# A change to a kernel

A Trainium2 kernel in raw Bass. Each change is traced through the code before it is run; then its result is given, and at the end why.

## The inputs

The reference program's inputs, by name, type and shape:

~~~text
L0_attn_u: float32 [2, 2048, 512]
L0_attn_in_proj_w: float32 [512, 2192]
L0_attn_conv_weight: float32 [4, 1024]
L0_attn_conv_bias: float32 [1024]
L0_attn_A_log: float32 [16]
L0_attn_dt_bias: float32 [16]
L0_attn_D_param: float32 [16]
L0_attn_norm_scale: float32 [1024]
L0_attn_out_proj_w: float32 [1024, 512]
L0_ffn_SU_ug: float32 [512]
L0_ffn_SU_dp: float32 [2048]
L0_ffn_Wscale_ug: float32 [4096]
L0_ffn_Wscale_dp: float32 [512]
L0_ffn_W_up: float32 [2048, 512]
L0_ffn_W_gate: float32 [2048, 512]
L0_ffn_W_down: float32 [512, 2048]
~~~

## The kernel

This version passes the check below. Parts that the changes do not touch are left out, as marked.

~~~python
import concourse.bass as bass
from concourse import mybir
from contextlib import ExitStack
F32 = mybir.dt.float32
F16 = mybir.dt.float16
BF16 = mybir.dt.bfloat16
I32 = mybir.dt.int32
AX_X = mybir.AxisListType.X
ALU = mybir.AluOpType
ACT = mybir.ActivationFunctionType
P = 128
BATCH, SEQ, DM = 2, 2048, 512
DI, NS, NH, HD, TAPS = 1024, 64, 16, 64, 4
DPROJ = 2 * DI + 2 * NS + NH
FF = 2048
TB = 256
NT = TB // P
NBLK = SEQ // TB
NBLOCKS = BATCH * NBLK
KD = DM // P
CX = DI // P
KF = FF // P
BC0 = 2 * DI
NBC = 2 * NS + NH
LN_EPS, RMS_EPS = 1e-5, 1e-6
LA_MIN = -1000.0
RSQRT_SEED = float(0x5F3759DF - (1 << 22) + (1 << 30))
PEAK = 2.0 ** 15
XN_SCALE = 2.0 ** 11
H_SCALE = PEAK / DM
Y_SCALE = PEAK / 1024
H_UNDO = 0.5 * H_SCALE / (PEAK * XN_SCALE) ** 2
WI_GROUPS = [((0, DI), 0), ((DI, DI), 2), ((BC0, 2 * NS), 4), ((BC0 + 2 * NS, NH), 5)]
TIMELINE = """
# ... lines 35 to 40 left out
F6 D4 dec03 vw01 int01 st00
F7 D5 itr01 st01 ssq0 dq10 dq11
F8 D6 dec10 z00
F9 D7 z01 dec11 vw10
F10 D8 int10 yt00 yt01
F11 D9 itr10 O0 st10 dq12 dq13
F12 D10 dec12 dec13 vw11 ln
F13 D11 int11 itr11 st11 ssq1
z10 F14 D12 z11
F15 D13 xt0 xt1 yt10 D14 yt11 D15 O1 fin
""".split()
PREPARATION = {-1: "sq0 ba0 bb0", 0: "nq0", 1: "nb0", 2: "nq1", 3: "nb1 nq2", 4: "nb2 nq3", 5: "nb3 nq4", 6: "nb4 nq5", 7: "nb5 ws wi0",
               8: "dsc0 wi1", 9: "dsc1", 10: "dsc2 wi2", 11: "dsc3", 12: "wi3", 14: "dsq0", 15: "dsq1", 16: "dsq2", 17: "dsq3",
               18: "dx0", 19: "dx1", 20: "dx2", 21: "dx3", 28: "pk",
               33: "wo0", 34: "wo1", 35: "wo2", 36: "wo3", 37: "wo4", 38: "wo5", 39: "wo6", 40: "wo7"}
RING_READER = {"bc": "dve", "xp": "act", "qk": "act", "cs": "act", "G": "dve", "vt": "act", "dec": "act",
               "int": "dve", "itr": "dve", "st": "dve", "z": "dve", "yt": "dve", "xt": "dve"}
BANKS = 4
def kind(step):
    return step.rstrip("0123456789")
def index(step):
    return [int(c) for c in step[len(kind(step)):]]
RING = [s for s in TIMELINE if kind(s) in RING_READER]
NR = len(RING)
NR_ACT = sum(RING_READER[kind(s)] == "act" for s in RING)
NR_DVE = NR - NR_ACT
def filled(step):
    return RING.index(step) + 1
def emptied(step):
    who = RING_READER[kind(step)]
    return sum(RING_READER[kind(s)] == who for s in RING[:RING.index(step) + 1])
def before(step):
    n = RING.index(step)
    if n >= BANKS:
        return RING[n - BANKS], 0
    return [s for m, s in enumerate(RING) if m % BANKS == n][-1], 1
def program(nc, u, in_w, conv_w, conv_b, a_log, dt_bias, d_param, norm_scale, out_w,
# ... lines 78 to 81 left out
    gate_v = w_gate.rearrange("(g t p) k -> g p t k", t=4, p=P)
    down_v = w_down.rearrange("(t p) k -> p t k", p=P)
    GR = FF // DM
    ctx = ExitStack()
    with ctx:
        def sem(name):
            return ctx.enter_context(nc.semaphore(name))
        def sb(name, shape, dt=F32):
            return ctx.enter_context(nc.sbuf_tensor(name, shape, dt))
        banks = [ctx.enter_context(nc.psum_tensor(f"bank{n}", [P, 512], F32)) for n in range(8)]
        wi = sb("wi", [P, KD, 2, DPROJ], F16)
        wug = sb("wug", [P, KD, 2, 2 * FF], F16)
        wd = sb("wd", [P, KF, 2, DM], F16)
        wo = sb("wo", [P, CX, 2, DM], F16)
        conv = sb("conv", [P, (TAPS + 1) * CX])
        row3 = sb("row3", [P, 3, NH])
        ident = sb("ident", [P, P])
        upto = sb("upto", [P, P])
        after = sb("after", [P, P])
        ones = sb("ones", [P, P])
        upto16 = sb("upto16", [P, P], F16)
        after16 = sb("after16", [P, P], F16)
        gate_scale = sb("gate_scale", [P, KF])
        scal = sb("scal", [P, 5])
        S_BC, S_DT, S_Z, S_Y, S_OUT = (scal[:, n:n + 1] for n in range(5))
        WS_UG, WS_DP, SU_UG, SU_DP, NORM, CONVW, CONVB = 0, 32, 36, 40, 56, 64, 96
        vec_loaded, bcast_loaded, wi_loaded, wo_loaded, wo_early = (sem(n) for n in ("vec_loaded", "bcast_loaded", "wi_loaded", "wo_loaded", "wo_early"))
        down_loaded = sem("down_loaded")
        consts_made, cols_filled, cols_ready = sem("consts_made"), sem("cols_filled"), sem("cols_ready")
        had_ready, negexp_ready = sem("had_ready"), sem("negexp_ready")
        nat_loaded, nat_squared, half_done, mixed_done, mixed_used = (sem(n) for n in ("nat_loaded", "nat_squared", "half_done", "mixed_done", "mixed_used"))
        wt_filled, wt_copied, hw_filled, hw_high, hw_stored = (sem(n) for n in ("wt_filled", "wt_copied", "hw_filled", "hw_high", "hw_stored"))
        piece_squared, piece_summed, norms_filled, norms_taken = (sem(n) for n in ("piece_squared", "piece_summed", "norms_filled", "norms_taken"))
        wi_scales, wi_high, wi_split, down_squared, down_scaled, down_mixed, down_last = (sem(n) for n in ("wi_scales", "wi_high", "wi_split", "down_squared", "down_scaled", "down_mixed", "down_last"))
        peaks_ready, peaks_turned, peaks_diag, peaks_filled, all_scales, wo_high = (sem(n) for n in ("peaks_ready", "peaks_turned", "peaks_diag", "peaks_filled", "all_scales", "wo_high"))
        prepared = sem("prepared")
        with ExitStack() as prep:
            def tmp(name, shape, dt=F32):
                return prep.enter_context(nc.sbuf_tensor(name, shape, dt))
            big = tmp("big", [P, 4 * FF])
            down_nat = big[:, :].rearrange("p (t k) -> p t k", t=4)
            pair = tmp("pair", [P, 2, 4, DM])
            wo_nat = pair[:, :, :, :].rearrange("p s t n -> p (s t) n")
            wo32 = wo[:, :, :, :].rearrange("p a s n -> p (a s n)").bitcast(F32).rearrange("p (s t n) -> p s t n", s=2, t=4)
            nat, half = pair[:, 0, :, :], pair[:, 1, :, :]
            mixed = [wo32[:, n, :, :] for n in range(2)]
            down_mix = wd[:, :, :, :].rearrange("p a s n -> p (a s n)").bitcast(F32).rearrange("p (t k) -> p t k", t=4)
            zx_nat = [[wug[:, a, s, FF:2 * FF].bitcast(F32) for s in range(2)] for a in range(KD)]
            bc_nat = tmp("bc_nat", [P, KD, NBC])
            wi_flat = wi[:, :, :, :].rearrange("p a s n -> p (a s n)")
            wo_first = wi_flat[:, 0:2 * CX * DM].bitcast(F32).rearrange("p (a n) -> p a n", a=CX)
# ... lines 133 to 141 left out
            pw = tmp("pw", [P, 32])
            nat_scale = tmp("nat_scale", [P, 36])
            gu = tmp("gu", [P, KF])
            cmax = tmp("cmax", [P, 7])
# ... lines 146 to 151 left out
            UG_UNITS = 2 * GR * KD
            UNITS = UG_UNITS + KF
            def down_stage(stage):
                return (down_nat, down_mix) if stage % 2 == 0 else (down_mix, down_nat)
            def wi_src(a, col, w):
                if col >= BC0:
                    return bc_nat[:, a, col - BC0:col - BC0 + w]
                return zx_nat[a][col // DI][:, col % DI:col % DI + w]
            NORM_BLOCKS = [[(wo_first[:, a, :], cols[:, NORM + a:NORM + a + 1]) for a in range(CX)]]
            NORM_BLOCKS += [[(wi_src(a, c, w), 1.0) for a in range(KD)]
                            for c, w in [(c, 512) for c in range(0, BC0, 512)] + [(BC0, NBC)]]
            PIECE = [sum(len(b) for b in NORM_BLOCKS[:n]) for n in range(len(NORM_BLOCKS) + 1)]
            steps = {n: [] for n in range(-1, UNITS)}
            for n, what in PREPARATION.items():
                steps[n] += what.split()
            for g in range(1, 2 * GR):
                steps[max(4 * g - 6, -1)] += [f"sq{g}", f"ba{g}"]
                steps[max(4 * g - 5, 0)] += [f"bb{g}"]
            ORDER = steps[-1] + ["T0"]
            for n in range(UNITS):
                ORDER += ([f"T{n + 1}"] if n + 1 < UNITS else []) + [f"H{n}"] + steps[n]
            def parse(step):
                k = kind(step)
                return k, int(step[len(k):] or 0)
            block = ctx.enter_context(nc.Block())
            @block.sync
            def _(sp):
                def load_group(g):
                    sp.dma_start(nat, (up_v[g] if g < GR else gate_v[g - GR])).then_inc(nat_loaded, 16)
                for at, rows, src in ((WS_UG, 32, ws_ug), (WS_DP, 4, ws_dp), (SU_UG, 4, su_ug), (SU_DP, 16, su_dp), (NORM, 8, norm_scale), (CONVB, 8, conv_b)):
                    sp.dma_start(vec[at:at + rows, :], src.rearrange("(r p) -> r p", p=P)).then_inc(vec_loaded, 16)
                sp.dma_start(vec[CONVW:CONVW + 32, :], conv_w.rearrange("j (r p) -> (j r) p", p=P)).then_inc(vec_loaded, 16)
                for n, row in enumerate((dt_bias, a_log, d_param)):
                    sp.dma_start(brow[0:1, n * NH:(n + 1) * NH], row.rearrange("(a h) -> a h", a=1)).then_inc(bcast_loaded, 16)
                sp.dma_start(wo_first, out_w.rearrange("(a p) n -> p a n", p=P)).then_inc(wo_early, 16)
                for g in range(1, 2 * GR):
                    sp.wait_ge(nat_squared, g)
                    sp.wait_ge(half_done, g)
                    load_group(g)
                    if g == 1:
                        in_v = in_w.rearrange("(a p) n -> p a n", p=P)
                        for s in range(2):
                            sp.dma_start(wug[:, :, s, FF:2 * FF].bitcast(F32), in_v[:, :, s * DI:(s + 1) * DI]).then_inc(wi_loaded, 16)
                        sp.dma_start(bc_nat[:, :, :], in_v[:, :, BC0:DPROJ]).then_inc(wi_loaded, 16)
                    if g in (2, 3):
                        t = 2 * (g - 2)
                        sp.dma_start(down_nat[:, t:t + 2, :], down_v[:, t:t + 2, :]).then_inc(down_loaded, 16)
                sp.wait_ge(nat_squared, 2 * GR)
                sp.wait_ge(mixed_done, 2 * GR)
                sp.dma_start(wo_nat, out_w.rearrange("(a p) n -> p a n", p=P)).then_inc(wo_loaded, 16)
                sp.sem_inc(prepared, 1)
            @block.gpsimd
            def _(pool):
                pool.memset(ones[:, :], 1.0)
                pool.memset(ones16[:, :], 1.0)
                pool.memset(ident[:, :], 0.0)
                pool.iota(hi0, [[0, P]], base=0, channel_multiplier=1)
                pool.iota(hi1, [[1, P]], base=0, channel_multiplier=0).then_inc(consts_made, 1)
                pool.wait_ge(consts_made, 1)
                pool.affine_select(out=ident[:, :], in_=ident[:, :], compare_op=ALU.not_equal, fill=1.0,
                                   base=0, pattern=[[-1, P]], channel_multiplier=1)
                pool.affine_select(out=upto[:, :], in_=ones[:, :], compare_op=ALU.is_ge, fill=0.0,
                                   base=0, pattern=[[1, P]], channel_multiplier=-1)
                pool.affine_select(out=after[:, :], in_=ones[:, :], compare_op=ALU.is_gt, fill=0.0,
                                   base=0, pattern=[[-1, P]], channel_multiplier=1).then_inc(consts_made, 1)
                pool.wait_ge(consts_made, 2)
                pool.tensor_copy(upto16[:, :], upto[:, :])
                pool.tensor_copy(after16[:, :], after[:, :]).then_inc(consts_made, 1)
                pool.wait_ge(down_scaled, KD - 1)
                for stage in range(4):
                    if stage:
                        pool.wait_ge(down_mixed, stage)
                    if stage == 1:
                        pool.wait_ge(down_squared, KD - 1)
                    a, b = down_stage(stage)
                    va, vb = (x[:, 0:KD - 1, :].rearrange("p t (m c w) -> p (t m) c w", c=2, w=P << stage) for x in (a, b))
                    pool.tensor_tensor(vb[:, :, 0, :], va[:, :, 0, :], va[:, :, 1, :], ALU.add)
                    pool.tensor_tensor(vb[:, :, 1, :], va[:, :, 0, :], va[:, :, 1, :], ALU.subtract).then_inc(down_mixed, 1)
                pool.sem_inc(prepared, 1)
            @block.scalar
            def _(act):
                act.dma_start(nat, up_v[0]).then_inc(nat_loaded, 16)
                act.wait_ge(cols_filled, 1)
                nc.scalar.activation(cols[:, 0:104], banks[6][:, 0:104], ACT.Copy)
                nc.scalar.activation(row3[:, 0, :], banks[6][:, 128:128 + NH], ACT.Copy)
                nc.scalar.activation(row3[:, 1, :], banks[6][:, 128 + NH:128 + 2 * NH], ACT.Exp)
                nc.scalar.activation(row3[:, 2, :], banks[6][:, 128 + 2 * NH:128 + 3 * NH], ACT.Copy).then_inc(negexp_ready, 1)
                act.wait_ge(cols_ready, 1)
                for step in ORDER:
                    k, n = parse(step)
                    if k == "sq":
                        act.drain()
                        act.wait_ge(nat_loaded, 16 * (n + 1))
                        if n >= GR:
                            act.wait_ge(norms_taken, 6)
                        for t in range(4):
                            if n < GR:
                                dump = wug[:, t, 0, n * 512:(n + 1) * 512].bitcast(BF16)
                            else:
                                dump = banks[6 + t % 2][:, :]
                                if t == 2:
                                    act.drain()
                            ins = nc.scalar.activation(dump, nat[:, t, :], ACT.Square,
                                                       scale=cols[:, 4 * n + t:4 * n + t + 1], accum_out=nsq[:, 4 * n + t:4 * n + t + 1])
                        ins.then_inc(nat_squared, 1)
                    elif k == "nq":
                        if n == 0:
                            act.wait_ge(wo_early, 16)
                        if n == 1:
                            act.wait_ge(wi_loaded, 3 * 16)
                        for m, (src, scale) in enumerate(NORM_BLOCKS[n], PIECE[n]):
                            if m >= 8:
                                act.wait_ge(piece_summed, m - 7)
                            nc.scalar.activation(square[m % 8][:, 0:src.shape[-1]], src, ACT.Square, scale=scale).then_inc(piece_squared, 1)
                    elif k == "T":
                        act.wait_ge(wt_filled, n + 1)
                        if n >= 2:
                            act.wait_ge(hw_filled, n - 1)
                        nc.scalar.activation(wt[n % 2][:, :], banks[n % 2][:, :], ACT.Copy).then_inc(wt_copied, 1)
                    elif k == "H":
                        act.wait_ge(hw_filled, n + 1)
                        g, a = divmod(n, KD)
                        if n < UG_UNITS:
                            if n == GR * KD:
                                act.wait_ge(wi_split, 1)
                            dst, sc = wug[:, a, 0, g * 512:(g + 1) * 512], cols[:, SU_UG + a:SU_UG + a + 1]
                        else:
                            a = n - UG_UNITS
                            dst, sc = wd[:, a, 0, :], down_store[:, a:a + 1]
                        nc.scalar.activation(dst, banks[2 + n % 4][:, :], ACT.Copy, scale=sc).then_inc(hw_high, 1)
                    elif k == "wi":
                        act.wait_ge(wi_scales, 1)
                        for (c, w), s in WI_GROUPS:
                            ins = nc.scalar.activation(wi[:, n, 0, c:c + w], wi_src(n, c, w), ACT.Copy, scale=glob[:, s:s + 1])
                        ins.then_inc(wi_high, 1)
                    elif k == "dsq":
                        act.drain()
                        act.wait_ge(down_scaled, n + 1)
                        act.wait_ge(wi_split, 1)
                        nc.scalar.activation(wug[:, KD - 1, 0, FF:2 * FF].bitcast(BF16), down_nat[:, n, :], ACT.Square,
                                             scale=float(FF) ** 0.5, accum_out=nsq[:, 32 + n:33 + n]).then_inc(down_squared, 1)
                    elif k == "pk":
                        act.wait_ge(all_scales, 1)
                    elif k == "wo":
                        act.wait_ge(wo_loaded, 16)
                        act.wait_ge(mixed_used, 2 * GR)
                        nc.scalar.activation(wo[:, n, 0, :], wo_nat[:, n, :], ACT.Copy, scale=wo_store[:, n:n + 1]).then_inc(wo_high, 1)
                act.drain().then_inc(prepared, 1)
            @block.vector
            def _(dve):
# ... lines 302 to 304 left out
                for s in (4, 2, 1):
                    nc.vector.tensor_scalar(hi0, hi2, s, None, ALU.logical_shift_right)
                    dve.drain()
                    nc.vector.tensor_tensor(hi2, hi0, hi2, ALU.bitwise_xor)
                    dve.drain()
                nc.vector.tensor_scalar(hi0, hi2, 1, None, ALU.bitwise_and)
                dve.drain()
                nc.vector.tensor_scalar(had[:, :], hi0, -2.0, 1.0, ALU.mult, ALU.add).then_inc(had_ready, 1)
                def power_above(sq, out):
                    s, o = sq.bitcast(I32), out.bitcast(I32)
                    nc.vector.tensor_scalar(o, s, 23, None, ALU.logical_shift_right)
                    dve.drain()
                    nc.vector.tensor_scalar(o, o, 129.0, None, ALU.add)
                    dve.drain()
                    nc.vector.tensor_scalar(o, o, 1, 23, ALU.logical_shift_right, ALU.logical_shift_left)
                    dve.drain()
                def inverse_power(x, out):
                    nc.vector.tensor_scalar(out.bitcast(I32), x.bitcast(I32), -1.0, float(254 << 23), ALU.mult, ALU.add)
                    dve.drain()
                def butterfly(src, dst, w):
                    vs = src.rearrange("p t (m c w) -> p (t m) c w", c=2, w=w)
                    vd = dst.rearrange("p t (m c w) -> p (t m) c w", c=2, w=w)
                    nc.vector.tensor_tensor(vd[:, :, 0, :], vs[:, :, 0, :], vs[:, :, 1, :], ALU.add)
                    return nc.vector.tensor_tensor(vd[:, :, 1, :], vs[:, :, 0, :], vs[:, :, 1, :], ALU.subtract)
                def peaks():
# ... lines 330 to 333 left out
                    nc.vector.reduce_max(peak[:, 1:2], nsq[:, 32:36], AX_X).then_inc(peaks_ready, 1)
                    nc.vector.tensor_scalar(gate_scale[:, :], pw[:, KF:2 * KF], 0.5 * undo, None, ALU.mult)
                    dve.wait_ge(peaks_turned, 1)
                    nc.vector.reduce_max(peak2[:, 0:1], banks[6][0:2, 0:P], AX_X)
                    dve.drain()
                    nc.vector.tensor_scalar(peak2[:, 1:3], ident[0:2, 0:2], peak2[:, 0:1], None, ALU.mult).then_inc(peaks_diag, 1)
                    dve.wait_ge(peaks_filled, 1)
                    nc.vector.tensor_copy(glob[:, 8:10], banks[7][:, 0:2])
# ... lines 342 to 346 left out
                    dve.drain()
                    nc.vector.tensor_scalar(glob[:, 10:11], glob[:, 10:11], 1.0 / (H_SCALE * PEAK), None, ALU.mult)
                    nc.vector.tensor_scalar(glob[:, 11:12], glob[:, 11:12], 1.0 / (Y_SCALE * PEAK), None, ALU.mult)
                    dve.drain()
                    nc.vector.tensor_tensor(S_OUT, glob[:, 10:11], glob[:, 11:12], ALU.max)
                    dve.drain()
                    inverse_power(S_OUT, glob[:, 12:13])
                    inverse_power(cpw[:, 0:1], glob[:, 13:14])
                    nc.vector.tensor_scalar(glob[:, 14:15], glob[:, 12:13], 1.0 / H_SCALE, None, ALU.mult)
                    nc.vector.scalar_tensor_tensor(glob[:, 15:16], cpw[:, 0:1], 1.0 / Y_SCALE, glob[:, 12:13], ALU.mult, ALU.mult)
                    nc.vector.scalar_tensor_tensor(S_Y, glob[:, 13:14], Y_SCALE, S_Z, ALU.mult, ALU.mult)
                    dve.drain()
                    nc.vector.scalar_tensor_tensor(down_store[:, :], gu[:, :], glob[:, 14:15], cols[:, SU_DP:SU_DP + KF], ALU.mult, ALU.mult)
                    nc.vector.tensor_scalar(wo_store[:, :], cols[:, NORM:NORM + CX], glob[:, 15:16], None, ALU.mult).then_inc(all_scales, 1)
                    dve.wait_ge(all_scales, 1)
                undo = 1.0 / (PEAK * XN_SCALE)
                for step in ORDER:
                    k, n = parse(step)
                    if k == "ba":
                        dve.wait_ge(nat_loaded, 16 * (n + 1))
                        butterfly(nat, half, P).then_inc(half_done, 1)
                        if n == 0:
                            dve.wait_ge(negexp_ready, 1)
                            nc.vector.tensor_scalar(row3[:, 1, :], row3[:, 1, :], -1.0, None, ALU.mult)
                            nc.vector.tensor_scalar(conv[:, :], cols[:, CONVW:CONVW + (TAPS + 1) * CX], 0.5, None, ALU.mult)
                            nc.vector.tensor_scalar(nat_scale[:, 32:36], cols[:, WS_DP:WS_DP + 4], float(FF) ** -0.5, None, ALU.mult).then_inc(cols_ready, 1)
                    elif k == "bb":
                        dve.wait_ge(nat_squared, n + 1)
                        c = slice(4 * n, 4 * n + 4)
                        power_above(nsq[:, c], pw[:, c])
                        if n >= 2:
                            dve.wait_ge(mixed_used, n - 1)
                        butterfly(half, mixed[n % 2], 2 * P)
                        inverse_power(pw[:, c], nat_scale[:, c])
                        nc.vector.scalar_tensor_tensor(nat_scale[:, c], nat_scale[:, c], PEAK * float(DM) ** -0.5, cols[:, c], ALU.mult, ALU.mult)
                        dve.drain()
                        for t in range(4):
                            ins = nc.vector.tensor_scalar(mixed[n % 2][:, t, :], mixed[n % 2][:, t, :], nat_scale[:, 4 * n + t:4 * n + t + 1], None, ALU.mult)
                        ins.then_inc(mixed_done, 1)
                    elif k == "H":
                        dve.wait_ge(hw_high, n + 1)
                        g, a = divmod(n, KD)
                        if n < UG_UNITS:
                            dst, sc = wug[:, a, :, g * 512:(g + 1) * 512], cols[:, SU_UG + a:SU_UG + a + 1]
                        else:
                            a = n - UG_UNITS
                            dst, sc = wd[:, a, :, :], down_store[:, a:a + 1]
                        nc.vector.scalar_tensor_tensor(dst[:, 1, :], banks[2 + n % 4][:, :], sc, dst[:, 0, :], ALU.mult, ALU.subtract).then_inc(hw_stored, 1)
                    elif k == "nb":
                        dve.wait_ge(norms_filled, n + 1)
                        o = banks[6 + n % 2]
                        if n == 5:
                            nc.vector.reduce_max(cmax[:, 4:5], o[:, 0:2 * NS], AX_X)
                            ins = nc.vector.reduce_max(cmax[:, 5:6], o[:, 2 * NS:NBC], AX_X)
                        else:
                            col = 6 if n == 0 else n - 1
                            ins = nc.vector.reduce_max(cmax[:, col:col + 1], o[:, :], AX_X)
                        ins.then_inc(norms_taken, 1)
                    elif k == "ws":
# ... lines 406 to 410 left out
                        inverse_power(cpw[:, 0:6], glob[:, 0:6])
                        nc.vector.tensor_scalar(glob[:, 0:6], glob[:, 0:6], PEAK, None, ALU.mult).then_inc(wi_scales, 1)
                        nc.vector.tensor_scalar(S_BC, cpw[:, 4:5], undo, None, ALU.mult)
                        nc.vector.tensor_scalar(S_DT, cpw[:, 5:6], undo, None, ALU.mult)
                        nc.vector.tensor_scalar(S_Z, cpw[:, 0:1], 0.5 * undo, None, ALU.mult)
                        nc.vector.tensor_scalar(glob[:, 6:7], cpw[:, 2:3], undo, None, ALU.mult)
                        dve.drain()
                        nc.vector.tensor_scalar(conv[:, 0:TAPS * CX], conv[:, 0:TAPS * CX], glob[:, 6:7], None, ALU.mult)
                    elif k == "wi":
                        dve.wait_ge(wi_high, n + 1)
                        for (c, w), s in WI_GROUPS:
                            ins = nc.vector.scalar_tensor_tensor(wi[:, n, 1, c:c + w], wi_src(n, c, w), glob[:, s:s + 1], wi[:, n, 0, c:c + w],
                                                                 ALU.mult, ALU.subtract)
                        if n == KD - 1:
                            ins.then_inc(wi_split, 1)
                            dve.wait_ge(wi_split, 1)
                    elif k == "dsc":
                        dve.wait_ge(down_loaded, 16 * (n // 2 + 1))
                        nc.vector.tensor_scalar(down_nat[:, n, :], down_nat[:, n, :], nat_scale[:, 32 + n:33 + n], None, ALU.mult).then_inc(down_scaled, 1)
                    elif k == "dx":
                        dve.drain()
                        if n == 1:
                            dve.wait_ge(down_squared, KD)
                        a, b = down_stage(n)
                        butterfly(a[:, KD - 1:KD, :], b[:, KD - 1:KD, :], P << n).then_inc(down_last, 1)
                    elif k == "pk":
                        peaks()
                    elif k == "wo":
                        dve.wait_ge(wo_high, n + 1)
                        nc.vector.scalar_tensor_tensor(wo[:, n, 1, :], wo_nat[:, n, :], wo_store[:, n:n + 1], wo[:, n, 0, :], ALU.mult, ALU.subtract)
                dve.drain().then_inc(prepared, 1)
            @block.tensor
            def _(pe):
# ... lines 444 to 450 left out
                for step in ORDER:
# ... lines 452 to 459 left out
                                             start=m == PIECE[n], stop=m == PIECE[n + 1] - 1).then_inc(piece_summed, 1)
                        pe.wait_ge(piece_summed, PIECE[n + 1])
                        pe.sem_inc(norms_filled, 1)
                    elif k == "T":
                        g, a = divmod(n, KD)
                        if n < UG_UNITS:
                            if a == 0:
                                pe.wait_ge(mixed_done, g + 1)
                            src = mixed[g % 2]
                        else:
                            a = n - UG_UNITS
                            pe.wait_ge(down_mixed, 4)
                            pe.wait_ge(down_last, 4)
                            src = down_nat
                        if n >= 2:
                            pe.wait_ge(wt_copied, n - 1)
                        for t in range(4):
                            ins = nc.tensor.transpose(banks[n % 2][:, t * P:(t + 1) * P], src[:, t, a * P:(a + 1) * P], ident[:, :])
                        ins.then_inc(wt_filled, 1)
                        if n < UG_UNITS and a == KD - 1:
                            pe.wait_ge(wt_filled, n + 1)
                            pe.sem_inc(mixed_used, 1)
                    elif k == "H":
                        pe.wait_ge(wt_copied, n + 1)
                        if n >= 4:
                            pe.wait_ge(hw_stored, n - 3)
                        nc.tensor.matmul(banks[2 + n % 4][:, :], had[:, :], wt[n % 2][:, :], start=True, stop=True).then_inc(hw_filled, 1)
                    elif k == "pk":
                        pe.wait_ge(peaks_ready, 1)
                        pe.wait_ge(norms_taken, 6)
# ... lines 490 to 495 left out
        rs = sb("rs", [P, 4, NT])
        xnT = sb("xnT", [P, KD, 2, TB], F16)
        xc = [sb(f"xc{n}", [P, 2, TAPS - 1 + TB]) for n in range(2)]
        halo = sb("halo", [P, CX, TAPS - 1])
# ... lines 500 to 518 left out
        M = [Mx[:, n, :, :] for n in range(2)]
# ... lines 520 to 530 left out
        acc = banks[6:8]
        ring_filled, act_emptied, dve_emptied = sem("ring_filled"), sem("act_emptied"), sem("dve_emptied")
        ug_filled, h_ready, h_used = sem("ug_filled"), sem("h_ready"), sem("h_used")
        acc_filled, acc_emptied = sem("acc_filled"), sem("acc_emptied")
        tanh_gate, tanh_conv, tanh_z = sem("tanh_gate"), sem("tanh_conv"), sem("tanh_z")
        raw_ready, exps_done, ln_done, kq_ready = sem("raw_ready"), sem("exps_done"), sem("ln_done"), sem("kq_ready")
        conv_done, vT_ready, dr_ready, M_ready = sem("conv_done"), sem("vT_ready"), sem("dr_ready"), sem("M_ready")
        state_ready, vw_ready, y_ready, ssq_ready, yg_ready = (sem(n) for n in ("state_ready", "vw_ready", "y_ready", "ssq_ready", "yg_ready"))
        xn_ready, out_ready = sem("xn_ready"), sem("out_ready")
        h_whole, h_high, xn_high, y_high = sem("h_whole"), sem("h_high"), sem("xn_high"), sem("y_high")
        x_loaded, res_loaded, out_stored = sem("x_loaded"), sem("res_loaded"), sem("out_stored")
        def position(step):
            return ring[RING.index(step) % BANKS]
        def bcast(ap, n):
            return ap.unsqueeze(len(ap.shape)).to_broadcast(list(ap.shape) + [n])
        @block.sync
        def _(sp):
            sp.wait_ge(prepared, 5)
            sp.dma_start(xin[:, :, :], x_v[0]).then_inc(x_loaded, 16)
            def step(i, following):
                sp.wait_ge(ring_filled, (i + 1) * NR + filled("vt3"))
                sp.dma_start(xin[:, :, :], x_v[following]).then_inc(x_loaded, 16)
                sp.wait_ge(ring_filled, (i + 1) * NR + filled("itr11"))
                sp.dma_start(res[:, :, :], x_v[i]).then_inc(res_loaded, 16)
                sp.wait_ge(out_ready, (i + 1) * NT)
                sp.dma_start(out_v[i], res[:, :, :]).then_inc(out_stored, 16)
            sp.sem_inc(out_stored, 16)
            with sp.Fori(0, NBLOCKS - 1) as i:
                step(i, i + 1)
            step(NBLOCKS - 1, 0)
            sp.wait_ge(x_loaded, 16 * (NBLOCKS + 1))
            sp.wait_ge(out_stored, 16 * (NBLOCKS + 1))
        @block.tensor
        def _(pe):
# ... lines 565 to 568 left out
            def bank(i, s):
                prior, ago = before(s)
                reader, count = (act_emptied, NR_ACT) if RING_READER[kind(prior)] == "act" else (dve_emptied, NR_DVE)
                pe.wait_ge(reader, (i + 1 - ago) * count + emptied(prior))
                return position(s)
            def transpose_x(i, s):
                j, = index(s)
                pe.wait_ge(xn_ready, (i + 1) * NT + j + 1)
                o = bank(i, s)
                for a in range(KD):
                    ins = nc.tensor.transpose(o[:, a * P:(a + 1) * P], xin[:, j, a * P:(a + 1) * P], ident[:, :])
                ins.then_inc(ring_filled, 1)
            def products(out, pairs, first=True, last=True):
                for n, (lhsT, rhs) in enumerate(pairs):
                    ins = nc.tensor.matmul(out, lhsT, rhs, start=first and n == 0, stop=last and n == len(pairs) - 1)
                return ins
            def three(lhsT, rhs):
                return [(lhsT(0), rhs(0)), (lhsT(0), rhs(1)), (lhsT(1), rhs(0))]
            def body(i):
                for s in TIMELINE:
                    k, at = kind(s), index(s)
                    if k == "bc":
                        pe.wait_ge(dve_emptied, i * NR_DVE + emptied("xt1"))
                        o = bank(i, s)
                        for j in range(NT):
                            ins = products(o[:, j * NBC:(j + 1) * NBC],
                                           [pq for a in range(KD) for pq in three(lambda u: xnT[:, a, u, j * P:(j + 1) * P], lambda u: wi[:, a, u, BC0:DPROJ])])
                        ins.then_inc(ring_filled, 1)
                    elif k == "xp":
                        o = bank(i, s)
                        for c in range(2):
                            col = DI + (2 * at[0] + c) * P
                            ins = products(o[:, c * TB:(c + 1) * TB],
                                           [pq for a in range(KD) for pq in three(lambda u: wi[:, a, u, col:col + P], lambda u: xnT[:, a, u, :])])
                        ins.then_inc(ring_filled, 1)
                    elif k == "F":
# ... lines 605 to 701 left out
        def _(act):
# ... lines 703 to 706 left out
            def copy_xn(i, s):
                j, = index(s)
                act.wait_ge(ring_filled, (i + 1) * NR + filled(s))
                nc.scalar.activation(xnT[:, :, 0, j * P:(j + 1) * P], position(s)[:, :].rearrange("p (a t) -> p a t", a=KD),
                                     ACT.Copy, scale=XN_SCALE).then_inc(xn_high, 1)
            def body(i):
                def ring_has(s):
                    act.wait_ge(ring_filled, (i + 1) * NR + filled(s))
                    return position(s)
                for s in TIMELINE:
                    k, at = kind(s), index(s)
                    if k == "xp":
                        o = ring_has(s)
                        act.wait_ge(conv_done, (i + 1) * 4 + at[0] - 1)
                        nc.scalar.activation(xc[at[0] % 2][:, :, TAPS - 1:],
                                             o[:, :].rearrange("p (c t) -> p c t", c=2), ACT.Copy).then_inc(act_emptied, 1)
                    elif k == "elu":
                        act.wait_ge(raw_ready, i + 2)
# ... lines 725 to 732 left out
                    elif k == "F":
# ... lines 734 to 736 left out
                        nc.scalar.activation(tg[c % 2][:, :], ug[c % 2][:, 0:TB], ACT.Tanh,
                                             scale=gate_scale[:, c:c + 1]).then_inc(tanh_gate, 1)
                        act.wait_ge(h_used, (i + 1) * KF + c - 2)
                        act.wait_ge(h_whole, (i + 1) * KF + c + 1)
                        nc.scalar.activation(h[c % 3][:, 0, :], tg[c % 2][:, :], ACT.Copy).then_inc(h_high, 1)
                    elif k == "qk":
                        o = ring_has(s)
                        nc.scalar.activation(qkT[:, :, :, :].rearrange("n a t p -> n (a t p)"), o[0:NS, :], ACT.Copy).then_inc(act_emptied, 1)
                    elif k == "cs":
                        o = ring_has(s)
# ... lines 747 to 749 left out
                    elif k == "vt":
                        o = ring_has(s)
                        nc.scalar.activation(v[:, :, 2 * at[0] * P:(2 * at[0] + 2) * P],
                                             o[:, :].rearrange("p (t c) -> p t c", t=NT), ACT.Copy).then_inc(act_emptied, 1)
                    elif k == "dec":
                        c, q = at
# ... lines 756 to 766 left out
                    elif k == "z":
                        act.drain()
                        o = ring_has(s)
                        act.wait_ge(yg_ready, (i + 1) * 4 + 2 * at[0] + at[1])
                        nc.scalar.activation(zt[:, :], o[:, :], ACT.Tanh, scale=S_Z).then_inc(tanh_z, 1)
                    elif k == "yt":
                        o = ring_has(s)
                        nc.scalar.activation(yT[:, 4 * at[1]:4 * at[1] + 4, 0, :],
                                             o[:, :].rearrange("p (a t) -> p a t", a=4), ACT.Copy).then_inc(y_high, 1)
                    elif k == "xt":
                        copy_xn(i, s)
# ... lines 778 to 818 left out
        def _(dve):
# ... lines 820 to 824 left out
            def rsqrt(xh, y, a):
                nc.vector.tensor_scalar(a.bitcast(I32), xh.bitcast(I32), 1, None, ALU.logical_shift_right)
                dve.drain()
                nc.vector.tensor_scalar(y.bitcast(I32), a.bitcast(I32), -1.0, RSQRT_SEED, ALU.mult, ALU.add)
                dve.drain()
                for _ in range(3):
                    for j in range(xh.shape[-1]):
                        c = slice(j, j + 1)
                        nc.vector.tensor_scalar(a[:, c], y[:, c], y[:, c], xh[:, c], ALU.mult, ALU.mult)
                    dve.drain()
                    nc.vector.scalar_tensor_tensor(y, a, 1.5, y, ALU.add, ALU.mult)
                    dve.drain()
# ... lines 837 to 850 left out
            def body(i):
                def ring_has(s):
                    dve.wait_ge(ring_filled, (i + 1) * NR + filled(s))
                    return position(s)
                for s in TIMELINE:
# ... lines 856 to 879 left out
                    elif k == "cv":
                        n = at[0]
                        dve.wait_ge(act_emptied, (i + 1) * NR_ACT + emptied(f"xp{n}"))
                        dve.wait_ge(ring_filled, (i + 1) * NR + (0 if n < 2 else filled(f"vt{n - 2}")))
                        x = xc[n % 2]
                        nc.vector.tensor_copy(x[:, :, 0:TAPS - 1], halo[:, 2 * n:2 * n + 2, :])
# ... lines 886 to 976 left out
            def low_xn(i, s):
                j, = index(s)
                dve.wait_ge(xn_high, (i + 1) * NT + j + 1)
                part = xnT[:, :, :, j * P:(j + 1) * P]
                nc.vector.scalar_tensor_tensor(part[:, :, 1, :], position(s)[:, :].rearrange("p (a t) -> p a t", a=KD), XN_SCALE,
                                               part[:, :, 0, :], ALU.mult, ALU.subtract).then_inc(dve_emptied, 1)
# ... lines 983 to 993 left out
_INS = ["u", "in_proj_w", "conv_weight", "conv_bias", "A_log", "dt_bias", "D_param", "norm_scale", "out_proj_w"]
_FFN = ["SU_ug", "SU_dp", "Wscale_ug", "Wscale_dp", "W_up", "W_gate", "W_down"]
def kernel(**inputs):
# ... lines 997 to 1002 left out
    for name in [f"L0_attn_{n}" for n in _INS] + [f"L0_ffn_{n}" for n in _FFN]:
        a = _np.ascontiguousarray(inputs[name])
        arrays[f"in_{name}_dram"] = a
        args.append(nc.dram_tensor(f"in_{name}_dram", a.shape, _mybir.dt.from_np(a.dtype), kind="ExternalInput").ap())
    shape = inputs["L0_attn_u"].shape
    out = nc.dram_tensor("out_0_dram", shape, _mybir.dt.float32, kind="ExternalOutput").ap()
# ... lines 1009 to 1012 left out
~~~

## The check

Each version is built for the chip and then run in the instruction-level simulator with its race detector on. The run must end, and the outputs must be finite and agree with the reference within bounds. A version can fail by a data race, a semaphore race, a deadlock, NaN or inf, wrong values, a read of memory that it has not written, or a refusal by the build. The simulator fills memory that was never written with NaN and refuses most reads of bytes that still belong to an earlier tile.

## Change 1, to the kernel above

~~~diff
--- before.py
+++ after.py
@@ -50,8 +50,8 @@
 F15 D13 xt0 xt1 yt10 D14 yt11 D15 O1 fin
 """.split()
 PREPARATION = {-1: "sq0 ba0 bb0", 0: "nq0", 1: "nb0", 2: "nq1", 3: "nb1 nq2", 4: "nb2 nq3", 5: "nb3 nq4", 6: "nb4 nq5", 7: "nb5 ws wi0",
-               8: "dsc0 wi1", 9: "dsc1", 10: "dsc2 wi2", 11: "dsc3", 12: "wi3", 14: "dsq0", 15: "dsq1", 16: "dsq2", 17: "dsq3",
-               18: "dx0", 19: "dx1", 20: "dx2", 21: "dx3", 28: "pk",
+               8: "wi1", 10: "wi2", 12: "dsc3 wi3", 16: "dsq0", 17: "dsq1", 18: "dsq2", 19: "dsq3",
+               20: "dx0", 21: "dx1", 24: "dx2", 25: "dx3", 28: "pk",
                33: "wo0", 34: "wo1", 35: "wo2", 36: "wo3", 37: "wo4", 38: "wo5", 39: "wo6", 40: "wo7"}
 RING_READER = {"bc": "dve", "xp": "act", "qk": "act", "cs": "act", "G": "dve", "vt": "act", "dec": "act",
                "int": "dve", "itr": "dve", "st": "dve", "z": "dve", "yt": "dve", "xt": "dve"}
@@ -109,7 +109,7 @@
         down_loaded = sem("down_loaded")
         consts_made, cols_filled, cols_ready = sem("consts_made"), sem("cols_filled"), sem("cols_ready")
         had_ready, negexp_ready = sem("had_ready"), sem("negexp_ready")
-        nat_loaded, nat_squared, half_done, mixed_done, mixed_used = (sem(n) for n in ("nat_loaded", "nat_squared", "half_done", "mixed_done", "mixed_used"))
+        nat_loaded, nat_squared, half_done, mixed_whole, mixed_done, mixed_used = (sem(n) for n in ("nat_loaded", "nat_squared", "half_done", "mixed_whole", "mixed_done", "mixed_used"))
         wt_filled, wt_copied, hw_filled, hw_high, hw_stored = (sem(n) for n in ("wt_filled", "wt_copied", "hw_filled", "hw_high", "hw_stored"))
         piece_squared, piece_summed, norms_filled, norms_taken = (sem(n) for n in ("piece_squared", "piece_summed", "norms_filled", "norms_taken"))
         wi_scales, wi_high, wi_split, down_squared, down_scaled, down_mixed, down_last = (sem(n) for n in ("wi_scales", "wi_high", "wi_split", "down_squared", "down_scaled", "down_mixed", "down_last"))
@@ -161,12 +161,15 @@
             NORM_BLOCKS += [[(wi_src(a, c, w), 1.0) for a in range(KD)]
                             for c, w in [(c, 512) for c in range(0, BC0, 512)] + [(BC0, NBC)]]
             PIECE = [sum(len(b) for b in NORM_BLOCKS[:n]) for n in range(len(NORM_BLOCKS) + 1)]
+            ACT_SCALES = GR
             steps = {n: [] for n in range(-1, UNITS)}
             for n, what in PREPARATION.items():
                 steps[n] += what.split()
             for g in range(1, 2 * GR):
                 steps[max(4 * g - 6, -1)] += [f"sq{g}", f"ba{g}"]
                 steps[max(4 * g - 5, 0)] += [f"bb{g}"]
+                if g >= ACT_SCALES:
+                    steps[4 * g - 4] += [f"sc{g}"]
             ORDER = steps[-1] + ["T0"]
             for n in range(UNITS):
                 ORDER += ([f"T{n + 1}"] if n + 1 < UNITS else []) + [f"H{n}"] + steps[n]
@@ -197,7 +200,7 @@
                         t = 2 * (g - 2)
                         sp.dma_start(down_nat[:, t:t + 2, :], down_v[:, t:t + 2, :]).then_inc(down_loaded, 16)
                 sp.wait_ge(nat_squared, 2 * GR)
-                sp.wait_ge(mixed_done, 2 * GR)
+                sp.wait_ge(mixed_whole, 2 * GR)
                 sp.dma_start(wo_nat, out_w.rearrange("(a p) n -> p a n", p=P)).then_inc(wo_loaded, 16)
                 sp.sem_inc(prepared, 1)
             @block.gpsimd
@@ -217,6 +220,10 @@
                 pool.wait_ge(consts_made, 2)
                 pool.tensor_copy(upto16[:, :], upto[:, :])
                 pool.tensor_copy(after16[:, :], after[:, :]).then_inc(consts_made, 1)
+                pool.wait_ge(cols_ready, 1)
+                for t in range(KD - 1):
+                    pool.wait_ge(down_loaded, 16 * (t // 2 + 1))
+                    pool.tensor_scalar(down_nat[:, t, :], down_nat[:, t, :], nat_scale[:, 32 + t:33 + t], None, ALU.mult).then_inc(down_scaled, 1)
                 pool.wait_ge(down_scaled, KD - 1)
                 for stage in range(4):
                     if stage:
@@ -254,6 +261,11 @@
                             ins = nc.scalar.activation(dump, nat[:, t, :], ACT.Square,
                                                        scale=cols[:, 4 * n + t:4 * n + t + 1], accum_out=nsq[:, 4 * n + t:4 * n + t + 1])
                         ins.then_inc(nat_squared, 1)
+                    elif k == "sc":
+                        act.wait_ge(mixed_whole, n + 1)
+                        for t in range(4):
+                            ins = nc.scalar.activation(mixed[n % 2][:, t, :], mixed[n % 2][:, t, :], ACT.Copy, scale=nat_scale[:, 4 * n + t:4 * n + t + 1])
+                        ins.then_inc(mixed_done, 1)
                     elif k == "nq":
                         if n == 0:
                             act.wait_ge(wo_early, 16)
@@ -286,7 +298,10 @@
                         ins.then_inc(wi_high, 1)
                     elif k == "dsq":
                         act.drain()
-                        act.wait_ge(down_scaled, n + 1)
+                        if n < KD - 1:
+                            act.wait_ge(down_scaled, n + 1)
+                        else:
+                            act.wait_ge(down_last, 1)
                         act.wait_ge(wi_split, 1)
                         nc.scalar.activation(wug[:, KD - 1, 0, FF:2 * FF].bitcast(BF16), down_nat[:, n, :], ACT.Square,
                                              scale=float(FF) ** 0.5, accum_out=nsq[:, 32 + n:33 + n]).then_inc(down_squared, 1)
@@ -379,10 +394,11 @@
                         butterfly(half, mixed[n % 2], 2 * P)
                         inverse_power(pw[:, c], nat_scale[:, c])
                         nc.vector.scalar_tensor_tensor(nat_scale[:, c], nat_scale[:, c], PEAK * float(DM) ** -0.5, cols[:, c], ALU.mult, ALU.mult)
-                        dve.drain()
-                        for t in range(4):
-                            ins = nc.vector.tensor_scalar(mixed[n % 2][:, t, :], mixed[n % 2][:, t, :], nat_scale[:, 4 * n + t:4 * n + t + 1], None, ALU.mult)
-                        ins.then_inc(mixed_done, 1)
+                        dve.drain().then_inc(mixed_whole, 1)
+                        if n < ACT_SCALES:
+                            for t in range(4):
+                                ins = nc.vector.tensor_scalar(mixed[n % 2][:, t, :], mixed[n % 2][:, t, :], nat_scale[:, 4 * n + t:4 * n + t + 1], None, ALU.mult)
+                            ins.then_inc(mixed_done, 1)
                     elif k == "H":
                         dve.wait_ge(hw_high, n + 1)
                         g, a = divmod(n, KD)
@@ -426,7 +442,7 @@
                             dve.wait_ge(wi_split, 1)
                     elif k == "dsc":
                         dve.wait_ge(down_loaded, 16 * (n // 2 + 1))
-                        nc.vector.tensor_scalar(down_nat[:, n, :], down_nat[:, n, :], nat_scale[:, 32 + n:33 + n], None, ALU.mult).then_inc(down_scaled, 1)
+                        nc.vector.tensor_scalar(down_nat[:, n, :], down_nat[:, n, :], nat_scale[:, 32 + n:33 + n], None, ALU.mult).then_inc(down_last, 1)
                     elif k == "dx":
                         dve.drain()
                         if n == 1:
@@ -469,7 +485,7 @@
                         else:
                             a = n - UG_UNITS
                             pe.wait_ge(down_mixed, 4)
-                            pe.wait_ge(down_last, 4)
+                            pe.wait_ge(down_last, 5)
                             src = down_nat
                         if n >= 2:
                             pe.wait_ge(wt_copied, n - 1)
~~~

### Trace

1. Hunks in order.
 - `PREPARATION`: dsc0..dsc2 leave; dsc3 goes to 12, dsq0..3 from 14..17 to 16..19, dx0..3 to 20, 21, 24, 25.
 - New semaphore `mixed_whole`.
 - `ACT_SCALES = GR` = 4; steps sc4..sc7 at 12, 16, 20, 24.
 - SP's wait before the `wo_nat` load moves from `mixed_done` to `mixed_whole`, both 8.
 - Pool scales rows t = 0..2 of `down_nat` in place, incrementing `down_scaled`.
 - ACT gets "sc": in-place scaling of `mixed[n % 2]`, incrementing `mixed_done`.
 - ACT dsq3 waits `down_last` 1.
 - DVE "bb" increments `mixed_whole` on its drain and scales only for n < 4.
 - DVE "dsc" increments `down_last`; PE waits `down_last` 5.

2. Constants: KD = 4, GR = 4, UG_UNITS = 2*4*4 = 32, UNITS = 48. `ORDER` for trip n is T(n+1), H(n), then `steps[n]`, with `PREPARATION` entries ahead of those appended by the g loop. Trip 12 is T13, H12, dsc3, wi3, sc4. Trip 16 is T17, H16, dsq0, sc5. Trip 19 is T20, H19, dsq3, bb6.

3. Can "sc" deadlock? For g = 4, bb4 is in trip 11 and sc4 in trip 12. DVE reaches bb4 after H11, which needs `hw_high` 12, already issued by ACT. bb4 waits `mixed_used` 3, given after T11, which PE issues in trip 10. T16, the first reader of group 4, is in trip 15, behind sc4. For g = 7: bb7 in 23, sc7 in 24, T28 in 27. The order is acyclic.

4. Are sc's data ready? `dve.drain().then_inc(mixed_whole, 1)` follows both the butterfly into `mixed[n % 2]` and the write of `nat_scale[:, c]`, and ACT waits n + 1. PE waits `mixed_done` g + 1 before its transposes. The next writer of that slot, bb(n+2), waits `mixed_used` n + 1, which PE gives after its reads. Closed.

5. `mixed_done` now has two incrementing engines. DVE gives 1..4 and ACT 5..8. ACT's fifth follows `mixed_whole` 5, which is a drain in bb4 behind bb3's scaling, so the fifth cannot overtake the fourth. SP's wait for `mixed_whole` 8 follows bb7's read of `half`, and `nat_squared` 8 covers ACT's reads of `nat`; ba7's read of `nat` precedes that same drain. Closed.

6. Pool operands: `down_nat`, fp32 in SBUF, and a [P, 1] scale from `nat_scale[:, 32:35]`. The scale comes from the DVE instruction that carries `cols_ready`, and Pool waits for it. For t = 0, 1 Pool waits `down_loaded` 16, for t = 2 it waits 32. The two loads share one semaphore, and the Trainium skill warns that two DMAs in flight on one semaphore can pass an early wait. The removed DVE dsc0 and dsc1 also waited at 16, and nothing held back the second load until they had passed, so the exposure itself is not new. It stays a small residual concern rather than a certain failure.

7. Pool stage 0 can now write `down_mix`, which is the storage of `wd`, much earlier than behind dsc2 in trip 10. The printed reader of stage 0's output is Pool stage 1, behind `down_mixed` 1. The definition of `square` is left out, so whether it shares `wd` is unknown; that stays outside the verdict.

8. Pool stage 1 rewrites rows 0..2 of `down_nat` after `down_squared` 3, thus after dsq0..dsq2. DVE dx1 rewrites row 3 after `down_squared` 4. `down_last` counts one from dsc3 and four from dx0..dx3, giving 5 for PE. dsc3 needs only `down_loaded` 32 and runs in trip 12, so dsq3 in trip 19 does not hang. Counts agree.

9. Does the later place of "dsq" leave its dump area free? The dump is `wug[:, KD - 1, 0, FF:2 * FF].bitcast(BF16)`, which is `wug[:, 3, 0, 2048:4096]`, all 2048 two-byte columns, since `down_nat[:, n, :]` is 2048 wide. Another writer is H for units with a = 3 and g >= 4: `dst = wug[:, a, 0, g * 512:(g + 1) * 512]`. Unit 19 has divmod(19, 4) = (4, 3), so H19 writes `wug[:, 3, 0, 2048:2560]`. H16, H17 and H18 have a = 0, 1, 2 and do not touch the dump.

10. dsq0, dsq1 and dsq2 in trips 16..18 precede H19 on ACT, so they only leave scratch that H19 overwrites. dsq3 is in trip 19, behind H19. Before the change it was in trip 17, ahead of H19. Now it writes squares over columns 2048:2560 of the high plane just stored there.

11. Is any reader in the way? DVE H19 waits `hw_high` 20 and runs `scalar_tensor_tensor(dst[:, 1, :], ..., dst[:, 0, :], ALU.mult, ALU.subtract)`, reading `wug[:, 3, 0, 2048:2560]`. ACT gives `hw_high` 20 with H19 and then does `act.drain()`, `act.wait_ge(down_last, 1)` and `act.wait_ge(wi_split, 1)`. Both waits are satisfied by DVE's trip 12 work, and the drain concerns ACT alone. None waits for `hw_stored` 20. The Trainium skill's overview says engines are independent and synchronise only through semaphores. The DVE read and the dsq3 write are therefore unordered on the same bytes.

12. Does a later line repair the stored values? The remaining a = 3 units, 23, 27 and 31, write 2560:3072, 3072:3584 and 3584:4096. Nothing printed rewrites 2048:2560. The high plane of the gate weights for that block stays squares, so wrong values would also follow wherever the race were not reported.

13. Ranking: the unordered access between ACT dsq3 and DVE H19 arises in preparation on every schedule, well before any output is compared. The damaged gate weights come second, and the hidden aliasing of `wd` stays unweighed. The forecast is a report of a data race on `wug[:, 3, 0, 2048:2560]`.

Verdict before the run: it fails with a data race (chance of passing: 3 in 100).

### Result

The version failed with a semaphore race.

~~~text
SemaphoreRace: Pool (I-111) waits for semaphore $105 down_loaded >= 16, which can be met by SP (I-72) (incremented it to 16) and also by SP (I-76) (incremented it to 32): on hardware the wait may pass after either.
~~~

## Trying a fix

Step 6 names the fault: Pool I-111 at `down_loaded` 16 can be met by SP I-72 or I-76, whose increments are unordered. Waiting for 32 counts both loads; DVE dsc3 already does. The late dsq3 of steps 9 to 12 is mended too, by the old trips 14 to 17.

~~~diff
--- before.py
+++ after.py
@@ -51,5 +51,5 @@
 """.split()
 PREPARATION = {-1: "sq0 ba0 bb0", 0: "nq0", 1: "nb0", 2: "nq1", 3: "nb1 nq2", 4: "nb2 nq3", 5: "nb3 nq4", 6: "nb4 nq5", 7: "nb5 ws wi0",
-               8: "wi1", 10: "wi2", 12: "dsc3 wi3", 16: "dsq0", 17: "dsq1", 18: "dsq2", 19: "dsq3",
+               8: "wi1", 10: "wi2", 12: "dsc3 wi3", 14: "dsq0", 15: "dsq1", 16: "dsq2", 17: "dsq3",
                20: "dx0", 21: "dx1", 24: "dx2", 25: "dx3", 28: "pk",
                33: "wo0", 34: "wo1", 35: "wo2", 36: "wo3", 37: "wo4", 38: "wo5", 39: "wo6", 40: "wo7"}
@@ -223,5 +223,5 @@
                 pool.wait_ge(cols_ready, 1)
                 for t in range(KD - 1):
-                    pool.wait_ge(down_loaded, 16 * (t // 2 + 1))
+                    pool.wait_ge(down_loaded, 2 * 16)
                     pool.tensor_scalar(down_nat[:, t, :], down_nat[:, t, :], nat_scale[:, 32 + t:33 + t], None, ALU.mult).then_inc(down_scaled, 1)
                 pool.wait_ge(down_scaled, KD - 1)
~~~

Every wait on `down_loaded` now asks for 32, its total, so no increment is left uncounted. SP needs nothing for either load that Pool gives only after this wait, so the wait can end. dsq3 in trip 17 precedes T19, whose copy leads through `hw_filled` to H19, and its wait for `down_last` 1 needs only trip 12. The open risk is Pool's earlier write into `wd`: a left-out line likely places `square`, perhaps there. Chance of passing: 72 in 100.

The patched version passed the check.

The run confirms that the two hunks together pass; neither was tested alone, so the need for the `dsq` move is unproven, and the patched version was not run on a chip. Waiting for 32 cures the fault, at the price of the overlap of rows 0 and 1 with the second load. The later `dsq` trips are given up. SP could instead wait for 16 before that load. Placing `square` in `wd` was a guess at left-out lines.

## Why change 1 failed

The message reports a wait that different increments can meet. An increment that the wait does not count is safe if it is ordered after the wait, or after the increments that the wait counts. The second load's increment is ordered after neither: SP issues that load without waiting for the first one or for Pool. Before the change, DVE had passed ba3's wait for `nat_loaded` 64, and SP issues that load after the first `down_nat` load. Likely the detector takes this as settling the first load, so that DVE's wait for 16 had nothing left to decide. The DMA page of the Trainium skill says that each engine's increment lands only after every earlier write from that engine. The full `nat_loaded` count therefore settles the first load where that later load runs on every engine that the first one used. Completion is not FIFO in general, and the definition of `up_v` is left out, so the printed code does not prove this.

The trace in hindsight. Step 6 reached the cause and dropped it: "the exposure itself is not new. It stays a small residual concern". It assumed that moving the wait from DVE to Pool changed nothing. Listing the waits ahead of each would have shown the difference: DVE had passed ba3, while Pool had passed only `consts_made` and `cols_ready`. It also cited the page's warning without applying it.

Steps 9 to 12 found a second fault that the printed code supports, but no run reported it. Step 13 ranked it first, though the Pool wait stands earlier in preparation. The patched version lacks that fault: dsq3 is in trip 17, ahead of H19 on ACT.

To carry over. When a wait on a DMA semaphore moves to another engine, list what that engine has already waited for, and check whether a second DMA on the same semaphore can be in flight. If it can, a wait for 16 does not identify the first load, unless an earlier wait of that engine already settles that load or the second load's increment is ordered after the wait or after the first load's increment.
